# A change to a kernel

A Trainium2 kernel in raw Bass. Each change is traced through the code before it is run; then its result is given, and at the end why.

## The inputs

From the reference program:

~~~python
kernel_name = 'mk_metaformer_d4_conv_nhwc384_r4_c60a18'
~~~

The reference program's inputs, by name, type and shape:

~~~text
x: float32 [16, 16, 16, 96]
L0_conv_Wqkv: float32 [96, 288]
L0_conv_bqkv: float32 [288]
L0_conv_Wm: float32 [96, 96]
L0_conv_bm: float32 [96]
L0_conv_rel_table: float32 [49, 3]
L0_ffn_W1: float32 [384, 96]
L0_ffn_b1: float32 [384]
L0_ffn_W2: float32 [96, 384]
L0_ffn_b2: float32 [96]
L1_conv_w_qkv: float32 [96, 288]
L1_conv_w_out: float32 [96, 96]
L1_conv_b_out: float32 [96]
L1_ffn_gate_w: float32 [96, 4]
L1_ffn_gate_b: float32 [4]
L1_ffn_w1: float32 [4, 96, 384]
L1_ffn_b1: float32 [4, 384]
L1_ffn_w2: float32 [4, 384, 96]
L1_ffn_b2: float32 [4, 96]
L2_conv_w_pw1: float32 [96, 192]
L2_conv_star_scale: float32 [1]
L2_conv_star_bias: float32 [1]
L2_conv_w1: float32 [2, 8, 24, 24]
L2_conv_b1: float32 [2, 8, 24]
L2_conv_w2: float32 [2, 8, 24, 24]
L2_conv_b2: float32 [2, 8, 24]
L2_conv_w_pw2: float32 [192, 96]
L2_ffn_gate_w: float32 [96, 4]
L2_ffn_gate_b: float32 [4]
L2_ffn_w1: float32 [4, 96, 384]
L2_ffn_b1: float32 [4, 384]
L2_ffn_w2: float32 [4, 384, 96]
L2_ffn_b2: float32 [4, 96]
L3_conv_pwconv1_w: float32 [96, 192]
L3_conv_act1_scale: float32 [1]
L3_conv_act1_bias: float32 [1]
L3_conv_fc1_w: float32 [96, 24]
L3_conv_mlp_scale: float32 [1]
L3_conv_mlp_bias: float32 [1]
L3_conv_fc2_w: float32 [24, 768]
L3_conv_complex_weights: float32 [14, 8, 4, 2]
L3_conv_pwconv2_w: float32 [192, 96]
L3_ffn_gate_w: float32 [96, 4]
L3_ffn_gate_b: float32 [4]
L3_ffn_w1: float32 [4, 96, 384]
L3_ffn_b1: float32 [4, 384]
L3_ffn_w2: float32 [4, 384, 96]
L3_ffn_b2: float32 [4, 96]
~~~

## The kernel

This version passes the check below. Parts that the changes do not touch are left out, as marked.

~~~python
import numpy as np
import concourse.bass as bass
from concourse import mybir
from contextlib import ExitStack
F32 = mybir.dt.float32
F32R = mybir.dt.float32r
ALU = mybir.AluOpType
ACT = mybir.ActivationFunctionType
AX = mybir.AxisListType
P = 128
IMGS, HW, C = 16, 16, 96
TOK = IMGS * HW * HW
TILES = TOK // P
GT = 4
GROUPS = TILES // GT
GTOK = GT * P
HEADS, DH = 3, 32
QSCALE = DH ** -0.5
HID, EXP = 384, 4
# ... lines 20 to 31 left out
FG = 5
# ... lines 33 to 36 left out
def program(nc, a, out):
    ctx = ExitStack()
    with ctx:
        def sb(name, shape, dt=F32):
            return ctx.enter_context(nc.sbuf_tensor(name, shape, dt))
        def sem(name):
            return ctx.enter_context(nc.semaphore(name))
        PS = ctx.enter_context(nc.psum_tensor("PS", [P, 8, 512], F32))
        def bank(i, n=512, rows=P):
            return PS[0:rows, i, 0:n]
        TB = bank(7, 512, C)
        GP = PS[:, 4, EXP * C:EXP * C + GT * 2 * EXP]
        X = sb("X", [P, TILES * C])
# ... lines 50 to 71 left out
        qT = sb("qT", [P, GTOK])
        V = sb("V", [P, GT, C])
        SC = sb("SC", [P, GT * HEADS * 64])
        mx = sb("mx", [P, HEADS * GT])
# ... lines 76 to 115 left out
        H = [sb(f"H{i}", [P, CK, GTOK]) for i in range(2)]
# ... lines 117 to 140 left out
        hflat = [H[i][:, :, :].rearrange("p a b -> p (a b)") for i in range(2)]
        WID = (2 * P, MED)
        R, HH = ([hflat[0][:, o:o + GT * w].rearrange("p (t m) -> p t m", t=GT) for w in WID] for o in (0, 1024))
        XP = [hflat[0][:, o:o + 1152].rearrange("p (c i r n) -> p c i r n", c=2, i=2, r=2) for o in (2048, 3200)]
        O1 = hflat[0][:, 4352:4352 + 1152].rearrange("p (q n) -> p q n", q=4)
        Z = hflat[1][:, 4608:4608 + 1152].rearrange("p (c i r n) -> p c i r n", c=2, i=2, r=2)
        CL = hflat[1][:, 0:1152].rearrange("p (c n) -> p c n", c=2)
        ZX = hflat[1][:, 1152:2304].rearrange("p (c n) -> p c n", c=2)
        XF = [hflat[0][0:C, o:o + 1024].rearrange("p (c r i f) -> p c r i f", c=2, r=2, i=2) for o in (2048, 3200)]
        HA = hflat[0][:, 4352:4352 + GT * MED].rearrange("p (t m) -> p t m", t=GT)
        OF = [hflat[1][:, o:o + 1024].rearrange("p (c i n) -> p c i n", c=2, i=2) for o in (2304, 3840)]
        PF3 = hflat[1][:, 3456:3456 + 384].rearrange("p (i n) -> p i n", i=2)
        OU = hflat[1][:, 2304:2304 + 1152].rearrange("p (c i r n) -> p c i r n", c=2, i=2, r=2)
        PA = [hflat[1][:, o:o + GT * HEADS * 32] for o in (3072, 3456)]
        kT = hflat[0][:, 4608:4608 + HEADS * GTOK].rearrange("p (h t) -> p h t", h=HEADS)
        Y1 = [hflat[1][:, o:o + CH * FT * P].rearrange("p (c n) -> p c n", c=CH) for o in (0, CH * FT * P)]
        FX = hflat[1][:, 2 * CH * FT * P:2 * CH * FT * P + FT * C].rearrange("p (t c) -> p t c", t=FT)
# ... lines 158 to 164 stand in the diff
        cwx = sb("cwx", [112, 2 * NF])
        RB = sb("RB", [112, 3, 2 * HF])
        CW = Y2[0:NF].rearrange("p t c -> p (t c)")[:, 0:8 * HF]
        CWS = sb("CWS", [P, 8 * HF], F32R)
        fc1 = sb("fc1", [C, 24])
# ... lines 170 to 182 left out
        MA = hflat[1][0:C, 0:1024].rearrange("p (q r n) -> p q r n", q=4, r=2)
        MB = hflat[1][0:C, 1152:2176].rearrange("p (q r n) -> p q r n", q=4, r=2)
        xin, x_first, watt, wffn, wmoe, wfft = (sem(n) for n in ("xin", "x_first", "watt", "wffn", "wmoe", "wfft"))
        ms_p, ms_v, split_v = (sem(n) for n in ("ms_p", "ms_v", "split_v"))
# ... lines 187 to 189 left out
        tp_pe, hi_a, lo_v, xt_used = (sem(n) for n in ("tp_pe", "hi_a", "lo_v", "xt_used"))
        xu = [sem(f"x_updated{i}") for i in range(8)]
        q_pe, k_pe, q_a, k_a, v_a, s_pe, sc_r, sc_a, mx_v, sub_v, exp_a = (
            sem(n) for n in ("q_pe", "k_pe", "q_a", "k_a", "v_a", "s_pe", "sc_r", "sc_a", "mx_v", "sub_v", "exp_a"))
        ptp_pe, pt_a, pt_v, tr_v, pv_pe, sum_v, rcp_v, nrm_v, ot_a, wo_pe = (
            sem(n) for n in ("ptp_pe", "pt_a", "pt_v", "tr_v", "pv_pe", "sum_v", "rcp_v", "nrm_v", "ot_a", "wo_pe"))
# ... lines 196 to 223 left out
        def xt(g, t):
            return X[:, ds(g * (GT * C) + t * C, C)]
        def xg(g):
            return X[:, ds(g * (GT * C), GT * C)]
        def walk(eng, body, first, lo, hi, last):
            for g in range(first, lo):
                body(g, g % 2)
            with eng.Fori(0, (hi + 1 - lo) // 2) as pair:
                body(2 * pair + lo, lo % 2)
                body(2 * pair + (lo + 1), 1 - lo % 2)
            for g in range(hi + 1, last + 1):
                body(g, g % 2)
        def has(g, n, least=0, most=GROUPS - 1):
            return not isinstance(g, int) or least <= g + n <= most
        HALF = (slice(0, P // 2), slice(P // 2, P))
        def after(eng, s, value):
            if not (isinstance(value, int) and value <= 0):
                eng.wait_ge(s, value)
# ... lines 242 to 250 stand in the diff
            walk(eng, body, first, 1, 4, GROUPS)
        def opening(g):
            return isinstance(g, int) and g == -1
        def closing(g, phase):
            return isinstance(g, int) and g == GROUPS - 1 and phase < 7
# ... lines 256 to 265 left out
        def eps_of(phase, n):
            return EPS[phase + 1] if isinstance(n, int) and n >= GROUPS else EPS[phase]
        @block.sync
        def _(sp):
            with nc.allow_non_contiguous_dma(reason="small weights"):
# ... lines 271 to 371 left out
            for g in range(GROUPS):
                sp.wait_ge(xu[7], g + 1)
                sp.dma_start(out[g * GTOK:(g + 1) * GTOK, :].rearrange("(i p) c -> p i c", p=P),
                             X[:, g * GT * C:(g + 1) * GT * C].rearrange("p (i c) -> p i c", c=C)).then_inc(stored, 16)
            sp.wait_ge(stored, 16 * GROUPS)
        @block.gpsimd
        def _(pool):
# ... lines 379 to 383 left out
            def normalise(m, eps, n, have, part, x, xn, turned, done):
# ... lines 385 to 389 left out
                pool.tensor_tensor(mdif[:, 0:n], stats[:, 0:n, 1], stats[:, 0:n, 4], ALU.subtract)
# ... lines 391 to 398 left out
                pool.tensor_tensor(xn, x, rows(mean), ALU.subtract).then_inc(part, 1)
# ... lines 400 to 405 left out
            def prep(phase, k, n):
                x = xg(n - GROUPS if isinstance(n, int) and n >= GROUPS else n)
                normalise(8 * k + n, eps_of(phase, n), GT, st_v, ag_p, x, XN[:], tp_pe, xn_p)
            def attention(phase, k):
# ... lines 410 to 416 stand in the diff
                    if has(g, 3, 2, PREPS[phase]):
                        prep(phase, k, g + 3)
                    if has(g, 0):
                        pool.wait_ge(gate_v, NGV * b + NGV)
                        after(pool, xu[phase], g)
                        pool.tensor_tensor(GB, G[:].unsqueeze(3).to_broadcast([P, GT, EXP, C]),
                                           B2[e][:].unsqueeze(1).to_broadcast([P, GT, EXP, C]), ALU.mult).then_inc(gb_p, 1)
                        pool.wait_ge(gb_p, n + 1)
                        pool.tensor_tensor(GB[:, :, 0:2, :], GB[:, :, 0:2, :], GB[:, :, 2:4, :], ALU.add).then_inc(gb_p, 1)
                        pool.wait_ge(gb_p, n + 2)
                        pool.tensor_tensor(GB[:, :, 0, :], GB[:, :, 0, :], GB[:, :, 1, :], ALU.add).then_inc(gb_p, 1)
                    if has(g, 1):
                        pool.wait_ge(gate_v, NGV * (b + 1) + 4)
                        pool.tensor_tensor(ex[:, :, :].rearrange("p t e -> p (t e)"), euler[:],
                                           dl[:, :, :].rearrange("p t e -> p (t e)"), ALU.pow).then_inc(gexp_p, 1)
                    if has(g, 0):
                        pool.wait_ge(gb_p, n + 3)
                        pool.wait_ge(comb_v, 4 * b + 4)
                        x = xg(g).rearrange("p (t c) -> p t c", t=GT)
                        pool.tensor_tensor(x, x, GB[:, :, 0, :], ALU.add).then_inc(xu[phase], 1)
# ... lines 437 to 483 left out
        def _(act):
# ... lines 485 to 496 left out
            def prep_hi(m, p, ups=None):
# ... lines 498 to 502 left out
                act.activation(XH[p][0:C, :], turned(m), ACT.Copy).then_inc(hi_a, 1)
            def ffn_hi(q):
                act.wait_ge(ft_pe, q + 1)
                act.activation(FH[0:C, :].rearrange("p (u n) -> p u n", u=2), PS[0:C, FT_BANKS[min(q, 1)], 0:3 * P], ACT.Copy)\
                   .then_inc(fh_a, 1)
            def attention(phase, ka):
                bs = 32 if ka == 0 else 64
                def body(g, p):
                    n, m = 8 * ka + g, 8 * ka + g
                    if ka == 0 and isinstance(g, int) and g == GROUPS - 1:
                        ffn_hi(0)
                    if has(g, 0) and ka == 1:
                        after(act, pv_pe, n)
                        for u in range(2):
                            act.wait_ge(ptp_pe, 2 * g + u + 1)
                            act.activation(PTC[:, u * 6 * bs:(u + 1) * 6 * bs], bank(u, 6 * bs), ACT.Copy).then_inc(pt_a, 1)
                    if has(g, 1):
                        act.wait_ge(sub_v, n + 2)
                        act.activation(SC[:, 0:GT * HEADS * bs], SC[:, 0:GT * HEADS * bs], ACT.Exp).then_inc(exp_a, 1)
                    if has(g, 0):
                        act.wait_ge(pv_pe, n + 1)
# ... lines 524 to 530 stand in the diff
                    if has(g, 2) and not (ka == 1 and isinstance(g, int) and g == -2):
# ... lines 532 to 543 stand in the diff
                    if ka == 0 and isinstance(g, int) and g == -2:
                        prep_hi(1, 1)
                    if has(g, 1):
                        act.wait_ge(xt_used, m + 2)
# ... lines 548 to 554 stand in the diff
                ins = act.activation(kT[C:P, h, :].rearrange("p (r j) -> p r j", j=32),
                                     BI[C:P, h, :].unsqueeze(1).to_broadcast([P - C, GTOK // 32, 32]), ACT.Copy)
            ins.then_inc(bias_a, 1)
            prep_hi(0, 0)
            attention(0, 0)
# ... lines 560 to 566 left out
            def ffn_out(q):
                act.wait_ge(fd_pe, 2 * q + 2)
                after(act, xu[1], q)
                act.activation(Y2[:].rearrange("p (u t) c -> p u (t c)", u=2), PS[:, 3:5, 0:3 * C], ACT.Copy).then_inc(y2_a, 1)
            ffn_y1(0)
            ffn_hi(1)
            for q in range(FG):
# ... lines 574 to 580 left out
                    ffn_out(q - 1)
                for c in range(CH):
                    act.wait_ge(cl_v, 3 * q + c + 1)
                    after(act, fd_pe, 2 * (q - 1))
                    act.activation(YH[q % 2][:, c, :], Y1[q % 2][:, c, :], ACT.Gelu, scale=qs[:, 0:1]).then_inc(ge_a, 1)
# ... lines 586 to 595 stand in the diff
            def moe(phase, k, e):
                def gelus(b, p, lo, hi):
                    for c in GELUS[lo:hi]:
                        act.wait_ge(up_pe, CK * b + c + 1)
                        after(act, dn_pe, 4 * b - 4)
                        act.activation(H[p][:, c, :], bank(UB[c]), ACT.Gelu, bias=B1[e][:, c:c + 1]).then_inc(gelu_a, 1)
                def body(g, p):
                    if has(g, 1):
                        gelus(8 * e + g + 1, 1 - p, 0, 3)
                    if has(g, 2, 2, PREPS[phase]):
                        prep_hi(8 * k + g + 2, p, CK * (8 * e + g + 1))
                    if has(g, 1):
                        gelus(8 * e + g + 1, 1 - p, 3, CK)
                    if closing(g, phase) and phase == 3:
                        mix_relu(0, 3, -1)
                        mix_square(-1)
                        mix_spectrum(-1, 1)
                    if closing(g, phase) and phase == 5:
                        complex_weights()
                        routing_relu(0, 4)
                        mix_relu(1, 5, -1)
                        mix_star(-1, 0)
                        mix_star(-1, 1)
                        routing_exp(0, 4)
                        mix_image(-1, 1, 0)
                        mix_image(-1, 1, 1)
                        for i in range(2):
                            routing_hi(i, i)
                moe_walk(act, body)
            def mix_relu(kc, k, g):
# ... lines 626 to 629 left out
                for i in range(2):
                    if i == 1:
                        act.wait_ge(xt_used, 8 * k + g + 2)
                    ts = slice(2 * i, 2 * i + 2)
                    act.activation(R[kc][:, ts, :], bank(h_bank(kc, g, i), 2 * WID[kc]).rearrange("p (t m) -> p t m", t=2), ACT.Relu)\
                       .then_inc(r_a, 1)
            def mix_star(g, i):
                ts = slice(2 * i, 2 * i + 2)
                act.wait_ge(r_a, 2 * (8 + g + 1) + i + 1)
                act.activation(R[1][:, ts, :], R[1][:, ts, :], ACT.Square).then_inc(sq_a, 1)
# ... lines 640 to 643 left out
            def mix_square(g):
                for i in range(2):
                    ts = slice(2 * i, 2 * i + 2)
                    act.wait_ge(r_a, 2 * (g + 1) + i + 1)
                    act.activation(R[0][:, ts, :], R[0][:, ts, :], ACT.Square).then_inc(sq2_a, 1)
            def mix_spectrum(g, p):
                for n, j in enumerate(BY_IMAGE):
# ... lines 651 to 653 left out
                    act.activation(XP[1 - p][:, c, i, :, :], bank(dft_bank(g, j), 2 * FR).rearrange("p (r n) -> p r n", r=2), ACT.Copy,
                                   scale=SBc[0][:, 0:1]).then_inc(dc_a, 1)
# ... lines 656 to 663 left out
            def mix_out(kc, g):
# ... lines 665 to 667 left out
                act.activation(PF3, PS[:, PBK, 0:4 * C].rearrange("p (i n) -> p i n", i=2), ACT.Copy).then_inc(ps_a, 2)
# ... lines 669 to 690 left out
            def routing_relu(i, n=2):
                w = n // 2
                act.wait_ge(f1_pe, i + w)
                act.activation(hr[:, 0:n], TB[0:24, 0:n], ACT.Relu, scale=1.0 / (HW * HW)).then_inc(rt_a, w)
# ... lines 695 to 707 left out
            def complex_weights():
                for j in range(4):
                    act.wait_ge(cw_pe, j + 1)
                    act.activation(CW[:, 2 * j * HF:2 * (j + 1) * HF], bank(CWB[j], 2 * HF, NF), ACT.Copy,
                                   scale=-1.0 if j == 3 else 1.0).then_inc(cw_a, 1)
# ... lines 713 to 738 left out
        def _(dve):
# ... lines 740 to 747 left out
            dve.memset(onesf[:], 1.0).then_inc(ms_v, 1)
            def halves(hi, lo, src, count):
                dve.tensor_copy(hi, src).then_inc(split_v, 1)
                dve.wait_ge(split_v, count + 1)
                dve.tensor_tensor(lo, src, hi.bitcast(F32), ALU.subtract).then_inc(split_v, 1)
            def prep_stats(m, n, prev, this):
                if isinstance(n, int) and n >= GROUPS:
                    dve.wait_ge(this, n - GROUPS + 1)
# ... lines 756 to 764 left out
            def prep_lo(m, p, pool=None):
                dve.wait_ge(hi_a, m + 1)
                dve.tensor_tensor(XL[p][0:C, :], turned(m), XH[p][0:C, :].bitcast(F32), ALU.subtract).then_inc(lo_v, 1)
                if pool is not None:
                    after(dve, f1_pe, pool - 1)
                    dve.tensor_reduce(pl[:, p, :], TB.rearrange("p (i n) -> p i n", i=2), AX.X, ALU.add).then_inc(pool_v, 1)
            def x6(q):
                return X[:, q * FT * C:(q + 1) * FT * C].rearrange("p (t c) -> p t c", t=FT)
# ... lines 773 to 777 left out
            def ffn_lo(q):
                dve.wait_ge(fh_a, q + 1)
                dve.tensor_tensor(FL[0:C, :].rearrange("p (u n) -> p u n", u=2), PS[0:C, FT_BANKS[min(q, 1)], 0:3 * P],
                                  FH[0:C, :].bitcast(F32).rearrange("p (u n) -> p u n", u=2), ALU.subtract)\
                   .then_inc(fl_v, 1)
            def first_max(q, c):
                dve.wait_ge(y1_a, 6 * q + 2 * c + 2)
                dve.tensor_reduce(am[:, 0, c:c + 1], Y1[q % 2][:, c, :], AX.X, ALU.max, apply_absolute_value=True).then_inc(ab_v, 1)
# ... lines 786 to 793 stand in the diff
                    if has(g, 3, 2, PREPS[phase]):
                        prep_stats(m + 3, g + 3, prev, upd)
                    if has(g, 2, 2, PREPS[phase]):
# ... lines 797 to 810 stand in the diff
                    if has(g, 1):
                        dve.wait_ge(exp_a, n + 2)
                        dve.tensor_reduce(sm[:], scv, AX.X, ALU.add).then_inc(sum_v, 1)
                        dve.wait_ge(sum_v, n + 2)
                        dve.reciprocal(rc[:], sm[:]).then_inc(rcp_v, 1)
                        dve.wait_ge(rcp_v, n + 2)
                        if ka == 1:
                            after(dve, ptp_pe, 2 * g + 2)
                            dve.tensor_tensor(PFC.rearrange("p (u j) -> p u j", j=bs), scv,
                                              rc[:].unsqueeze(2).to_broadcast([P, HEADS * GT, bs]), ALU.mult).then_inc(nrm_v, 1)
                        else:
                            dve.tensor_tensor(scv, scv, rc[:].unsqueeze(2).to_broadcast([P, HEADS * GT, bs]), ALU.mult)\
                               .then_inc(nrm_v, 1)
                            dve.wait_ge(nrm_v, n + 2)
                            after(dve, pv_pe, g)
                            dve.transpose(PA[1 - p], SC[:, 0:GT * HEADS * bs]).then_inc(tr_v, 1)
                    if ka == 0 and isinstance(g, int):
# ... lines 828 to 831 left out
                        if g == 5:
                            weight_signs()
                            dve.wait_ge(xn_p, 8)
                            dve.wait_ge(xu[0], 2)
# ... lines 836 to 838 left out
                            ffn_stats(1)
                            expert_weights(0)
                        if g == GROUPS - 1:
                            for c in range(CH):
                                first_max(0, c)
# ... lines 844 to 850 stand in the diff
                cols = slice(16 * k, 16 * k + 16)
                ins = dve.tensor_tensor(BI[C:P, :, cols], BI[C:P, :, cols], bm0[C:P, cols].unsqueeze(1).to_broadcast([P - C, HEADS, 16]), ALU.mult)
            ins.then_inc(bias_v, 1)
            dve.wait_ge(bias_v, 1)
            dve.tensor_tensor(BI[C:P], BI[C:P], bm1[C:P].unsqueeze(1).to_broadcast([P - C, HEADS, 32]), ALU.add).then_inc(bias_v, 1)
            dve.wait_ge(w_id, 16)
            dve.tensor_copy(qT[C:P, :].rearrange("p (r j) -> p r j", j=32),
                            ident[C:P, C:P].unsqueeze(1).to_broadcast([P - C, GTOK // 32, 32])).then_inc(bias_v, 1)
# ... lines 859 to 877 left out
            def weight_means():
                dve.wait_ge(wt_pe, 3)
                dve.tensor_scalar(gmean[:, 0:FG], bank(3, FG), 1.0 / (gs1 * C), None, ALU.mult)
                dve.tensor_scalar(gmean[:, 8:8 + FG], PS[:, 3, 16:16 + FG], 1.0 / (gs2 * HID), None, ALU.mult).then_inc(wt_v, 1)
# ... lines 882 to 902 left out
            def zero_rows(e, buffers):
                dve.wait_ge(dn_pe, 4 * GROUPS * (e + 1))
# ... lines 905 to 907 left out
            def mixer_weights():
# ... lines 909 to 912 left out
                dve.wait_ge(wfft, 16 * NWFFT)
                for i in range(2):
                    halves(PWh[i][:], PWl[i][:], PWr[i][:], MW + 3 * i)
                    w = BW1[:, :, 1, 0:64] if i == 0 else BW[1][64:P, :, 0:64]
                    if i == 0:
# ... lines 918 to 926 stand in the diff
            def second_row(r):
                dve.wait_ge(g2_pe, 2 * r + 1)
                dve.tensor_reduce(gmx[:, 1:2], PS[0:1, 7, 256:256 + P], AX.X, ALU.max).then_inc(gm2_v, 1)
            def second_scale(r):
                dve.wait_ge(g2_pe, 2 * r + 2)
                dve.tensor_scalar(qe[:, 1:2], PS[:, 7, 384:385], QEPS, 1.0 / QB, ALU.add, ALU.mult).then_inc(qs2_v, 1)
# ... lines 933 to 938 left out
                dve.scalar_tensor_tensor(x6(r), Y2[:], qs[:, 1:2], x6(r), ALU.mult, ALU.add).then_inc(xu[1], 1)
            ffn_stats(2)
            for q in range(FG):
# ... lines 942 to 956 left out
                dve.tensor_reduce(am1[:, 0:1], am[:, 0, 0:CH], AX.X, ALU.max).then_inc(gm1_v, 1)
# ... lines 958 to 960 left out
                dve.tensor_reduce(gmx[:, 0:1], PS[0:1, 7, 0:P], AX.X, ALU.max).then_inc(gm1_v, 1)
# ... lines 962 to 969 left out
                dve.tensor_scalar(qe[:, 0:1], PS[:, 7, P:P + 1], QEPS, 1.0 / QB, ALU.add, ALU.mult).then_inc(qs1_v, 1)
# ... lines 971 to 984 left out
            def gating_head(b, m, b_layer):
                dve.wait_ge(xt_used, m + 1)
                dve.tensor_tensor(gs[:], GP.rearrange("p (t e) -> p t e", t=GT),
                                  GBr[b_layer][:].unsqueeze(1).to_broadcast([P, GT, 2 * EXP]), ALU.add).then_inc(gate_v, 1)
# ... lines 989 to 992 left out
                dve.tensor_reduce(smx[:], sc, AX.X, ALU.max).then_inc(gate_v, 1)
                dve.wait_ge(gate_v, NGV * b + 3)
                dve.tensor_tensor(dl[:], sc, smx[:].unsqueeze(2).to_broadcast([P, GT, EXP]), ALU.subtract).then_inc(gate_v, 1)
            def gating_tail(b):
# ... lines 997 to 1001 left out
                dve.tensor_reduce(s0[:], ex[:], AX.X, ALU.add).then_inc(gate_v, 1)
# ... lines 1003 to 1009 left out
                dve.tensor_reduce(rk[:], cg[:], AX.X, ALU.add).then_inc(gate_v, 1)
# ... lines 1011 to 1013 left out
                dve.tensor_reduce(s1[:], me[:], AX.X, ALU.add).then_inc(gate_v, 1)
# ... lines 1015 to 1019 left out
                dve.tensor_tensor(G[:], me[:], s0[:].unsqueeze(2).to_broadcast([P, GT, EXP]), ALU.mult).then_inc(gate_v, 1)
# ... lines 1021 to 1031 left out
            def moe(phase, k, e, pool_next=False):
                def body(g, p):
                    b, m = 8 * e + g, 8 * k + g
                    if closing(g, phase):
                        prep_lo(m + 2, p, 1 if pool_next else None)
                        gating_tail(b)
                        combine(b, g, 0)
                        if phase == 5:
                            routing_star(0, 4)
                        combine(b, g, 1)
                        prep_stats(m + 3, 2 + GROUPS, None, xu[phase])
                        if phase == 5:
                            routing_max(0, 4)
                        for i in range(2):
                            mix_halves(0 if phase == 3 else 1, -1, i)
                        if phase == 5:
                            routing_norm(0, 4)
                        combine(b, g, 2)
                        combine(b, g, 3)
                        if phase == 5:
                            for i in range(2):
                                routing_out(i, i)
                            complex_weights()
                        return
                    if has(g, 3, 2, PREPS[phase]):
                        prep_stats(m + 3, g + 3, xu[phase - 1], xu[phase])
                    if has(g, 0):
                        gating_tail(b)
                        combine(b, g, 0)
                    if has(g, 2, 2, PREPS[phase]):
                        prep_lo(m + 2, p, g + 2 - GROUPS if pool_next and isinstance(g, int) and g + 2 >= GROUPS else None)
                    if has(g, 0):
                        combine(b, g, 1)
                    if has(g, 1):
                        gating_head(b + 1, m + 1, e)
                    if has(g, 0):
                        for t in range(2, GT):
                            combine(b, g, t)
                moe_walk(dve, body)
            def mix_halves(kc, g, i):
# ... lines 1072 to 1080 left out
                dve.tensor_tensor(o[:, 2 * i + 1, :], x[:, 2 * i, :], x[:, 2 * i + 1, :], ALU.subtract).then_inc(h_v, 1)
# ... lines 1082 to 1084 left out
            def mixer2(g, p):
# ... lines 1086 to 1088 left out
                if has(g, -1):
# ... lines 1090 to 1098 left out
                    dve.tensor_tensor(O[:, :, 1, 0:16], O[:, :, 1, 0:16], O[:, :, 1, 2 * HF:], ALU.subtract).then_inc(fold_v, 1)
# ... lines 1100 to 1119 left out
            def routing_max(i, n=2):
# ... lines 1121 to 1123 left out
                dve.tensor_reduce(lmx[:, :, 0:n], L.rearrange("p f c i -> p c i f"), AX.X, ALU.max).then_inc(rt_v, w)
# ... lines 1125 to 1127 left out
            def routing_norm(i, n=2):
                w = n // 2
                dve.wait_ge(le_a, i + w)
                dve.tensor_reduce(lsum[:, :, 0:n], le[:, :, :, 0:n].rearrange("p f c i -> p c i f"), AX.X, ALU.add).then_inc(rt_v, w)
# ... lines 1132 to 1135 left out
                dve.tensor_tensor(RTm[:, :, 0:n, :].rearrange("p c i f -> p f c i"), le[:, :, :, 0:n],
                                  lrc[:, :, 0:n].unsqueeze(1).to_broadcast([C, NF, 2, n]), ALU.mult).then_inc(rt_m, w)
            def routing_out(i, p):
                dve.wait_ge(rt_h, i + 1)
                dve.tensor_tensor(RT[p][32:32 + NF, :, :].rearrange("p q c -> p (q c)"), bank(route_bank(i), 4 * C, NF),
                                  RT[p][0:NF, :, :].rearrange("p q c -> p (q c)").bitcast(F32), ALU.subtract).then_inc(rt_x, 1)
            def complex_weights():
# ... lines 1143 to 1147 left out
                dve.tensor_tensor(CWS[64:64 + NF, :], CW[:], CWS[0:NF, :].bitcast(F32), ALU.subtract).then_inc(cw_v, 1)
# ... lines 1149 to 1191 left out
        def _(pe):
# ... lines 1193 to 1196 left out
            def terms(o, w, x, k, moving):
                wh, wl = w
                xh, xl = x
                for a, b, rows, first, last in ((wh, xh, k, True, False), (wh, xl, C, False, False), (wl, xh, k, False, True)):
                    ins = pe.matmul(o, a[0:rows], b[0:rows], start=first, stop=last) if moving else \
                        pe.matmul(o, b[0:rows], a[0:rows], start=first, stop=last)
                return ins
# ... lines 1204 to 1222 left out
            def weight_sums():
                pe.wait_ge(wt_v, 3)
                pe.matmul(PS[:, 3, 0:FG], onesf[0:C, :], gsum[0:C, 0:FG], start=True, stop=True)
                pe.matmul(PS[:, 3, 16:16 + FG], onesf[:], gsum2[:, 0:FG], start=True, stop=True).then_inc(wt_pe, 1)
# ... lines 1227 to 1240 left out
            def attention(phase, ka):
                def weights(i):
                    return WAh[ka][:, i * C:(i + 1) * C], WAl[ka][:, i * C:(i + 1) * C]
                k = C + 1 if ka == 0 else C
                bs = 32 if ka == 0 else 64
                def body(g, p):
                    n, m = 8 * ka + g, 8 * ka + g
                    more = has(g, 1)
                    if ka == 0 and isinstance(g, int) and g == GROUPS - 1:
                        pe.wait_ge(q_a, GROUPS)
                        pe.wait_ge(k_a, GROUPS)
                        pe.wait_ge(ot_a, GROUPS - 1)
                        ffn_turn(0)
                    if more:
                        pe.wait_ge(q_a, n + 2)
                        pe.wait_ge(k_a, n + 2)
                        if has(g, 0):
                            pe.wait_ge(sub_v, n + 1)
                        if isinstance(g, int) and g == -1:
# ... lines 1260 to 1290 stand in the diff
                            pe.wait_ge(xu[phase], g - 1)
# ... lines 1292 to 1306 stand in the diff
                            after(pe, ot_a, n)
                            if ka == 0:
                                pe.wait_ge(wt_v, 5)
                        for t in range(GT):
                            if ka == 1:
# ... lines 1312 to 1318 stand in the diff
                                    keys = slice(q * bs, (q + 1) * bs)
                                    for h in range(HEADS):
                                        rows = slice(h * DH, (h + 1) * DH)
                                        ins = pe.matmul(PS[rows, q, t * bs:(t + 1) * bs], V[keys, t, rows],
                                                        PA[p][keys, (t * HEADS + h) * bs:(t * HEADS + h + 1) * bs], start=True, stop=True)
                        ins.then_inc(pv_pe, 1)
                    if has(g, 2) and not (ka == 1 and isinstance(g, int) and g == -2):
# ... lines 1326 to 1332 stand in the diff
                                pe.wait_ge(ot_a, n + 1)
                            terms(bank(0, 512, C), weights(0), x, k, True).then_inc(q_pe, 1)
                    if ka == 0 and isinstance(g, int) and g == -2:
                        weight_turns()
                        prep_turn(1)
                    if more and not (ka == 1 and isinstance(g, int) and g == -1):
                        xh, xl = XH[1 - p], XL[1 - p]
                        if has(g, -1):
                            pe.wait_ge(xu[phase], g)
                        for t in range(GT):
                            ts = slice(t * P, (t + 1) * P)
                            ins = terms(PS[:, VW, t * C:(t + 1) * C], weights(2), (xh[:, ts], xl[:, ts]), k, False)
                        ins.then_inc(xt_used, 1)
                    if ka == 0 and isinstance(g, int) and g == -1:
                        weight_sums()
                    if has(g, 3, 2, PREPS[phase]):
                        prep_turn(m + 3, ka == 1 and has(g, 3))
                    if ka == 0 and isinstance(g, int) and g == GROUPS - 1:
                        pe.wait_ge(wt_v, 7)
# ... lines 1352 to 1358 stand in the diff
            pe.wait_ge(ms_v, 1)
            attention(0, 0)
            pe.wait_ge(xu[0], GROUPS)
            def down(q, t):
                if t == 0:
                    pe.wait_ge(ge_a, 3 * q + 3)
                    after(pe, y2_a, q)
                for rows in HALF:
                    pe.matmul(PS[rows, 3 + t // 3, (t % 3) * C:(t % 3 + 1) * C], onesf[:, rows], b2bc[:], start=True, stop=False)
                for c in range(CH):
                    for rows in HALF:
                        ins = pe.matmul(PS[rows, 3 + t // 3, (t % 3) * C:(t % 3 + 1) * C],
# ... lines 1371 to 1374 left out
            def second_max(r):
                pe.wait_ge(gm2_v, 2 * r + 1)
                pe.wait_ge(qs1_v, 2 * min(r + 2, FG) - 1)
                pe.transpose(PS[0:1, 7, 256:256 + P], am1[:, 1:2], ident[:]).then_inc(g2_pe, 1)
            def second_scale(r):
                pe.wait_ge(gm2_v, 2 * r + 2)
                pe.matmul(PS[:, 7, 384:385], onesf[0:1, :], gmx[:, 1:2], start=True, stop=True).then_inc(g2_pe, 1)
            def first_products():
                x = XH[0], XL[0]
                def weights(i):
                    return WAh[1][:, i * C:(i + 1) * C], WAl[1][:, i * C:(i + 1) * C]
                pe.wait_ge(lo_v, 9)
                pe.wait_ge(y1_a, 6 * FG)
                terms(bank(0, 512, C), weights(0), x, C, True).then_inc(q_pe, 1)
                terms(bank(1, 512, C), weights(1), x, C, True).then_inc(k_pe, 1)
                for t in range(GT):
                    ts = slice(t * P, (t + 1) * P)
# ... lines 1392 to 1394 left out
            for q in range(FG + 1):
                r, more, output = q - 2, q + 1 < FG, 0 < q
                if q == FG:
                    first_products()
                for t in range(FT):
# ... lines 1400 to 1406 left out
                    if t == 3:
# ... lines 1408 to 1414 left out
                        if q < FG:
                            pe.wait_ge(gm1_v, 2 * q + 1)
                            after(pe, qs2_v, 2 * r + 1)
                            pe.transpose(PS[0:1, 7, 0:P], am1[:, 0:1], ident[:]).then_inc(g1_pe, 1)
                    if t == 5 and q < FG:
                        pe.wait_ge(gm1_v, 2 * q + 2)
                        pe.matmul(PS[:, 7, P:P + 1], onesf[0:1, :], gmx[:, 0:1], start=True, stop=True).then_inc(g1_pe, 1)
# ... lines 1422 to 1429 left out
            def moe(phase, k, e, busy):
                def up(b, p, lo, hi, turned=None):
                    for c in range(lo, hi):
                        if isinstance(b, int) and b == 8 * e:
                            if c == busy:
                                pe.wait_ge(xu[phase - 1], GROUPS)
                            if c == 5:
                                pe.wait_ge(lo_v, 8 * k + 2)
                        if c == 11 and turned is not None:
                            pe.wait_ge(lo_v, turned)
                            if phase == 5 and isinstance(b, int) and b - 8 * e + 1 >= GROUPS:
                                pe.wait_ge(pool_v, b - 8 * e + 2 - GROUPS)
# ... lines 1442 to 1449 left out
                def gate(b, p):
                    after(pe, gate_v, NGV * b - NGV + 1)
                    for t in range(GT):
                        ts, o = slice(t * P, (t + 1) * P), 2 * t * EXP
# ... lines 1454 to 1456 left out
                def down(b, g, p, t):
                    Y = bank(4 + t % 2, EXP * C)
                    if t == 0:
                        if isinstance(g, int) and g == 0:
                            pe.wait_ge(xu[phase - 1], GROUPS)
# ... lines 1462 to 1471 left out
                def body(g, p):
                    b, m = 8 * e + g, 8 * k + g
                    if closing(g, phase):
                        prep_turn(m + 2, extra=(gelu_a, CK * (b + 1)))
                        if phase == 5:
                            complex_weights()
                        down(b, g, p, 0)
                        if phase == 5:
                            route_in(0, 0, 4)
                            pe.wait_ge(cw_a, 4)
                            mix_h(1, 5, -1, 1)
                        else:
                            pe.wait_ge(split_v, 14)
                            mix_h(0, 3, -1, 1)
                        down(b, g, p, 1)
                        if phase == 5:
                            route_logits(0, 4)
                        down(b, g, p, 2)
                        down(b, g, p, 3)
                        mix_dft(0 if phase == 3 else 1, -1)
                        if phase == 5:
                            route_turn(0, 4)
                        return
                    if has(g, 1):
                        pe.wait_ge(lo_v, m + 2)
                        pe.wait_ge(low_d[1 - p], 40 * (b + 1 - (1 - p)) + 80)
                        up(b + 1, 1 - p, 0, 6)
                    if has(g, 0):
                        down(b, g, p, 0)
                    if has(g, 2, 2, PREPS[phase]):
                        prep_turn(m + 2, extra=(gelu_a, CK * (b + 1) + (1 if has(g, 1) else 0)))
                    if has(g, 0):
                        down(b, g, p, 1)
                    if has(g, 1):
                        if has(g, 0):
                            pe.wait_ge(comb_v, 4 * b + 1)
                        gate(b + 1, 1 - p)
                        up(b + 1, 1 - p, 6, CK, m + 3 if has(g, 2, 2, PREPS[phase]) else None)
                    if has(g, 0):
                        if has(g, 1):
                            pe.wait_ge(gate_v, NGV * (b + 1) + 1)
                        down(b, g, p, 2)
                        down(b, g, p, 3)
                pe.wait_ge(row_d, 96 * (e + 1))
                moe_walk(pe, body)
            def mix_h(kc, k, g, p):
                m = 8 * k + g
                pe.wait_ge(lo_v, m + 2)
                for t in range(GT):
                    ts = slice(t * P, (t + 1) * P)
# ... lines 1522 to 1580 left out
            def mixer2(g, p):
# ... lines 1582 to 1588 left out
                if has(g, 0):
                    if isinstance(g, int) and g == 0:
                        pe.wait_ge(comb_v, 4 * GROUPS)
# ... lines 1592 to 1638 left out
            def mixer3(g, p):
                def weights(order):
                    for n in order:
                        pe.matmul(bank(WB[n], 8 * HF, C), RT[p][:, BY_IMAGE[n], :], CWS[:], start=True, stop=True).then_inc(w_pe, 1)
                if has(g, 1):
                    if has(g, 0):
                        pe.wait_ge(xf_a, 32 + 4 * g + 4)
                    if isinstance(g, int) and g == 0:
                        pe.wait_ge(comb_v, 8 * GROUPS)
# ... lines 1648 to 1664 left out
                if has(g, -1):
                    if not has(g, 0):
                        pe.wait_ge(xu[6], g - 1)
# ... lines 1668 to 1738 left out
    both = np.stack([inv2, inv2 * np.array([1, -1])[:, None, None]], 0)
# ... lines 1740 to 1744 left out
    rows = table[d[..., 0] * 7 + d[..., 1]].transpose(0, 2, 1)
# ... lines 1746 to 1759 left out
~~~

## The check

Each version is built for the chip and then run in the instruction-level simulator with its race detector on. The run must end, and the outputs must be finite and agree with the reference within bounds. A version can fail by a data race, a semaphore race, a deadlock, NaN or inf, wrong values, a read of memory that it has not written, or a refusal by the build. The simulator fills memory that was never written with NaN and refuses most reads of bytes that still belong to an earlier tile. The race detector takes semaphore waits and drains, with what follows from them, as order. Queue order serves between TensorE's matmuls and transposes, except in the row-tile case below; on another engine it does not order a compute instruction's write after an earlier compute instruction's read, whatever the distance. It also counts as data races, when nothing orders them, two engines on one PSUM bank and 32-partition quadrant, reads included; two matmuls from different row tiles of one tiling mode into one bank and quadrant; and two Pool instructions in which different Q7 cores both read or both write the same 16 partitions, the cores being counted from each operand's start partition. A wait on an engine's compute instruction covers its earlier compute instructions. Most reads of SBUF or PSUM bytes last written under another tensor's name are refused, padding included.

## Change 1, to the kernel above

~~~diff
--- before.py
+++ after.py
@@ -158,7 +158,8 @@
         FT_BANKS = (slice(0, 2), slice(5, 7))
         def turned(m):
             return bank(5 if isinstance(m, int) and m in (8, 9) else 7, 512, C)
-        KB, VW = (4, 1), 6
+        KB, QB1, VW = (4, 5), 4, 6
+        KT = hflat[0][:, 4608:4608 + GTOK]
         PFC = PF[:].rearrange("p h t j -> p (h t j)")[:, 0:GT * HEADS * 64]
         PTC = PT[:].rearrange("p h t -> p (h t)")[:, 0:GT * HEADS * 64]
         YH = [hflat[0][:, o:o + CH * FT * P].rearrange("p (c n) -> p c n", c=CH) for o in (0, CH * FT * P)]
@@ -242,9 +243,13 @@
         def scores(ka):
             if ka == 0:
                 return PS[:, 5:6, 0:GT * HEADS * 32].rearrange("p b (u t h j) -> p (b u) t h j", u=2, t=2, h=HEADS)
-            return PS[:, 2:4, 0:2 * HEADS * 64].rearrange("p u (t h j) -> p u t h j", t=2, h=HEADS)
-        def attention_walk(eng, body):
-            walk(eng, body, -2, 1, 4, GROUPS)
+            return PS[:, 2:5, 0:GT * 64].rearrange("p h (t j) -> p t h j", t=GT)
+        def attention_walk(eng, body, ka):
+            if ka == 0:
+                walk(eng, body, -2, 1, 4, GROUPS)
+            else:
+                for g in range(-2, GROUPS + 1):
+                    body(g, g % 2)
         def moe_walk(eng, body):
             walk(eng, body, -1, 1, 4, GROUPS - 1)
         def mixer_walk(eng, body, first):
@@ -410,7 +415,7 @@
                 def body(g, p):
                     if has(g, 3, 2, PREPS[phase]):
                         prep(phase, k, g + 3)
-                attention_walk(pool, body)
+                attention_walk(pool, body, k)
             def moe(phase, k, e):
                 def body(g, p):
                     b, n = 8 * e + g, 3 * (8 * e + g)
@@ -524,7 +529,7 @@
                         after(act, wo_pe, n)
                         if ka == 1:
                             act.activation(OT[0:C, :].rearrange("c (r w q) -> c w r q", w=2, q=8),
-                                           PS[0:C, 4:6, 0:GTOK // 2].rearrange("c w (r q) -> c w r q", q=8), ACT.Copy).then_inc(ot_a, 1)
+                                           PS[0:C, 0:2, 0:GTOK // 2].rearrange("c w (r q) -> c w r q", q=8), ACT.Copy).then_inc(ot_a, 1)
                         else:
                             act.activation(OT[0:C, :].rearrange("c (t q j) -> c q t j", t=GT, q=4),
                                            PS[0:C, 0:4, 0:GTOK // 4].rearrange("c q (t j) -> c q t j", t=GT), ACT.Copy).then_inc(ot_a, 1)
@@ -532,12 +537,15 @@
                         after(act, s_pe, n + 2)
                         if ka == 1:
                             act.wait_ge(q_pe, n + 3)
-                            act.activation(qT[0:C, :], bank(0, 512, C), ACT.Copy, scale=QSCALE).then_inc(q_a, 1)
+                            act.activation(qT[0:C, :], bank(QB1, 512, C), ACT.Copy, scale=QSCALE).then_inc(q_a, 1)
                         act.wait_ge(k_pe, n + 3)
-                        for h in range(HEADS):
-                            rows = slice(h * DH, (h + 1) * DH)
-                            ins = act.activation(kT[rows, h, :], PS[rows, KB[ka], :], ACT.Copy)
-                        ins.then_inc(k_a, 1)
+                        if ka == 1:
+                            act.activation(KT[0:C, :], bank(KB[1], 512, C), ACT.Copy).then_inc(k_a, 1)
+                        else:
+                            for h in range(HEADS):
+                                rows = slice(h * DH, (h + 1) * DH)
+                                ins = act.activation(kT[rows, h, :], PS[rows, KB[0], :], ACT.Copy)
+                            ins.then_inc(k_a, 1)
                         if ka == 0:
                             act.wait_ge(q_pe, n + 3)
                             act.activation(qT[0:C, :], bank(0, 512, C), ACT.Copy, scale=QSCALE).then_inc(q_a, 1)
@@ -548,7 +556,7 @@
                         act.activation(V[:].rearrange("p t c -> p (t c)"), bank(VW, GT * C), ACT.Copy).then_inc(v_a, 1)
                     if has(g, 3, 2, PREPS[phase]):
                         prep_hi(m + 3, 1 - p)
-                attention_walk(act, body)
+                attention_walk(act, body, ka)
             act.wait_ge(bias_v, 2)
             act.wait_ge(ms_v, 1)
             for h in range(HEADS):
@@ -586,10 +594,7 @@
             act.wait_ge(q_pe, 9)
             act.activation(qT[0:C, :], bank(0, 512, C), ACT.Copy, scale=QSCALE).then_inc(q_a, 1)
             act.wait_ge(k_pe, 9)
-            for h in range(HEADS):
-                rows = slice(h * DH, (h + 1) * DH)
-                ins = act.activation(kT[rows, h, :], PS[rows, 1, :], ACT.Copy)
-            ins.then_inc(k_a, 1)
+            act.activation(KT[0:C, :], bank(1, 512, C), ACT.Copy).then_inc(k_a, 1)
             ffn_out(FG - 1)
             prep_hi(9, 1)
             attention(2, 1)
@@ -786,8 +791,14 @@
             def attention(phase, ka, prev):
                 bs = 32 if ka == 0 else 64
                 scv = SC[:, 0:GT * HEADS * bs].rearrange("p (u j) -> p u j", j=bs)
-                scu = SC[:, 0:GT * HEADS * bs].rearrange("p (a v j) -> p a v j", a=2, j=bs)
-                S = scores(ka).rearrange("p u t h j -> p u (t h) j")
+                if ka == 0:
+                    scu = SC[:, 0:GT * HEADS * bs].rearrange("p (a v j) -> p a v j", a=2, j=bs)
+                    S = scores(0).rearrange("p u t h j -> p u (t h) j")
+                    top = mx[:].rearrange("p (u v) -> p u v", u=2)
+                else:
+                    scu = SC[:, 0:GT * HEADS * bs].rearrange("p (t h j) -> p t h j", t=GT, j=bs)
+                    S = scores(1)
+                    top = mx[:].rearrange("p (t h) -> p t h", t=GT)
                 upd = xu[phase]
                 def body(g, p):
                     n, m = 8 * ka + g, 8 * ka + g
@@ -797,14 +808,13 @@
                         prep_lo(m + 2, p)
                     if has(g, 1):
                         dve.wait_ge(s_pe, n + 2)
-                        dve.tensor_reduce(mx[:].rearrange("p (u v) -> p u v", u=2), S, AX.X, ALU.max).then_inc(mx_v, 1)
+                        dve.tensor_reduce(top, S, AX.X, ALU.max).then_inc(mx_v, 1)
                         dve.wait_ge(mx_v, n + 2)
                         if ka == 0:
                             after(dve, tr_v, g + 1)
                         else:
                             after(dve, nrm_v, n + 1)
-                        dve.tensor_tensor(scu, S, mx[:].rearrange("p (u v) -> p u v", u=2).unsqueeze(3)
-                                          .to_broadcast([P, 2, GT * HEADS // 2, bs]), ALU.subtract).then_inc(sub_v, 1)
+                        dve.tensor_tensor(scu, S, top.unsqueeze(3).to_broadcast(list(S.shape)), ALU.subtract).then_inc(sub_v, 1)
                     if has(g, -1):
                         dve.wait_ge(wo_pe, n)
                         dve.tensor_tensor(xg(g - 1), xg(g - 1), bank(6, GT * C), ALU.add).then_inc(upd, 1)
@@ -844,7 +854,7 @@
                     if ka == 1 and isinstance(g, int) and g == GROUPS:
                         mixer_weights()
                         expert_weights(1)
-                attention_walk(dve, body)
+                attention_walk(dve, body, ka)
             prep_stats(0, 0, (x_zero, 16), None)
             dve.wait_ge(w_bias, 48)
             for k in range(2):
@@ -918,9 +928,6 @@
                         dve.tensor_scalar(SBc[0][:, 2:3], SBc[0][:, 1:2], float(HW), None, ALU.mult)
                     dve.tensor_scalar(w, w, -1.0, None, ALU.mult).then_inc(split_v, 1)
             attention(0, 0, (xin, 16 * 3))
-            dve.wait_ge(xu[0], GROUPS)
-            dve.wait_ge(s_pe, GROUPS)
-            dve.memset(qT[C:P, :], 0.0).then_inc(ms_v, 1)
             def second_max(r):
                 dve.wait_ge(y2_a, r + 1)
                 dve.tensor_reduce(am1[:, 1:2], Y2[:], AX.XY, ALU.max, apply_absolute_value=True).then_inc(gm2_v, 1)
@@ -1260,31 +1267,28 @@
                             if ka == 0:
                                 pe.wait_ge(bias_v, 3)
                                 pe.wait_ge(bias_a, 1)
-                            else:
-                                pe.wait_ge(ms_v, 2)
                         for t in range(GT):
                             for w in range(P // bs):
                                 rows, ts = slice(w * bs, (w + 1) * bs), slice(t * P + w * bs, t * P + (w + 1) * bs)
-                                if ka == 1 and has(g, 0) and (t, w) == (GT - 1, 1):
-                                    pe.wait_ge(v_a, n + 1)
-                                    pe.wait_ge(nrm_v, n + 1)
-                                ins = pe.matmul(scores(ka)[rows, t // 2, t % 2], qT[:, ts], kT[:, :, ts], start=True, stop=True)
+                                if ka == 0:
+                                    ins = pe.matmul(scores(0)[rows, t // 2, t % 2], qT[:, ts], kT[:, :, ts], start=True, stop=True)
+                                else:
+                                    for h in range(HEADS):
+                                        hs = slice(h * DH, (h + 1) * DH)
+                                        ins = pe.matmul(scores(1)[rows, t, h], qT[hs, ts], KT[hs, ts], start=True, stop=True)
                         ins.then_inc(s_pe, 1)
                     if has(g, 0):
-                        if ka == 0 or not more:
-                            pe.wait_ge(v_a, n + 1)
+                        pe.wait_ge(v_a, n + 1)
                         if ka == 1:
-                            if not more:
-                                pe.wait_ge(nrm_v, n + 1)
-                                pe.wait_ge(q_a, n + 1)
-                                pe.wait_ge(k_a, n + 1)
+                            pe.wait_ge(nrm_v, n + 1)
+                            after(pe, ot_a, n)
                             for u in range(2):
                                 for v in range(2 * HEADS):
                                     for rows in HALF:
                                         o = (2 * HEADS * u + v) * bs
                                         ins = pe.matmul(PS[rows, u, v * bs:(v + 1) * bs], PFC[rows, o:o + bs], ident[rows, rows], start=True, stop=True)
                                 ins.then_inc(ptp_pe, 1)
-                        else:
+                        if ka == 0:
                             pe.wait_ge(tr_v, g + 1)
                     if has(g, -1):
                         if not has(g, 0):
@@ -1292,15 +1296,12 @@
                         pe.wait_ge(ot_a, n)
                         for t in range(GT):
                             for rows in HALF:
-                                if ka == 1 and has(g, 0) and (t, rows) == (GT - 1, HALF[1]):
-                                    pe.wait_ge(pt_a, 2 * g + 2)
                                 ins = pe.matmul(PS[rows, 6, t * C:(t + 1) * C], OT[:, t * P + rows.start:t * P + rows.stop],
                                                 WM[ka][:], start=True, stop=True)
                         ins.then_inc(wo_pe, 1)
                     if has(g, 0):
                         if ka == 1:
-                            if not has(g, -1):
-                                pe.wait_ge(pt_a, 2 * g + 2)
+                            pe.wait_ge(pt_a, 2 * g + 2)
                         elif isinstance(g, int) and g == GROUPS - 1:
                             pe.wait_ge(fl_v, 1)
                         if not has(g, -1):
@@ -1312,7 +1313,7 @@
                                 for w, keys in enumerate(HALF):
                                     for h in range(HEADS):
                                         rows = slice(h * DH, (h + 1) * DH)
-                                        ins = pe.matmul(PS[rows, 4 + w, t * bs:(t + 1) * bs], V[keys, t, rows],
+                                        ins = pe.matmul(PS[rows, w, t * bs:(t + 1) * bs], V[keys, t, rows],
                                                         PTC[keys, (t * HEADS + h) * bs:(t * HEADS + h + 1) * bs], start=True, stop=True)
                             else:
                                 for q in range(P // bs):
@@ -1326,7 +1327,8 @@
                         x = XH[p], XL[p]
                         pe.wait_ge(lo_v, m + 3)
                         if ka == 1:
-                            terms(bank(0, 512, C), weights(0), x, k, True).then_inc(q_pe, 1)
+                            pe.wait_ge(sub_v, n + 2)
+                            terms(bank(QB1, 512, C), weights(0), x, k, True).then_inc(q_pe, 1)
                         terms(bank(KB[ka], 512, C), weights(1), x, k, True).then_inc(k_pe, 1)
                         if ka == 0:
                             if has(g, 0):
@@ -1352,7 +1354,7 @@
                         pe.wait_ge(ot_a, GROUPS)
                         for j in range(6):
                             ffn_up(0, j)
-                attention_walk(pe, body)
+                attention_walk(pe, body, ka)
             pe.wait_ge(w_id, 16)
             prep_turn(0)
             pe.wait_ge(split_v, 2)
~~~

### Trace

1. The diff, in order.
 - Constants: `KB, QB1, VW = (4, 5), 4, 6`. For ka=1, K products go to bank 5 and q products to bank 4. `KT` is columns 4608:5120 of H0.
 - `scores(1)` becomes banks 2:5, one per head, 256 columns each. `attention_walk` takes `ka` and unrolls for ka=1.
 - Pool: only the walk call.
 - ACT: OT read from banks 0:2; q from bank 4; K as one copy into `KT[0:C]`; the same single copy in the prologue, from bank 1.
 - DVE: score view [P,4,3,64] and `top`; the `qT[C:P]` memset leaves with its `xu[0]` and `s_pe` waits and the `ms_v` increment.
 - PE: `ms_v` 2 wait gone; per-head score matmuls; new `ot_a` wait before the `ptp` products; v_a, nrm_v and pt_a waits moved; PV into banks 0/1; new `sub_v` wait before q.

2. Score operands. `qT[hs, ts]` and `KT[hs, ts]` are 32 rows starting at 0, 32 or 64, on the same partitions, with 64 columns. Output `scores(1)[rows, t, h]` is [64,64] at partition 0 or 64, bank 2+h, columns 64t. The start partitions are legal row and column positions in the Trainium skill's tiling section of the TensorE page. Both operands are F32.
 Can two row tiles meet in one bank and quadrant? Head h is row tile 32h and alone owns bank 2+h; w selects quadrants 0-1 or 2-3 from one row tile. No meeting.

3. Values. The old product contracted 128 rows over a `kT` with one head's rows per block. The new one contracts only that head's 32 rows. Rows 96:128 of qT and the other two `kT` blocks are no longer read for ka=1, so the zeroing memset has no remaining printed reader. `KT[0:C, :]` is written in full by ACT before `k_a`, which PE waits for, and its bytes belong to H0 under the same name. YH ends at 4608, so it does not overlap.

4. DVE views. S is "p h (t j) -> p t h j", shape [P,4,3,64], strides 64, 512, 1. That is three free dims, as the old [P,2,6,64] had. `top` is [P,4,3] from 12 values and broadcasts to S.shape. `scu` is ordered (t h j). `scv` and PFC use index t*3+h, and the PV slice `(t * HEADS + h) * bs` agrees. Only one tensor input is in PSUM.

5. Bank 4 through the loop.
 - Trip g=-1 (n=7): PE waits q_a 9 and k_a 9, writes group 0's scores into 2,3,4, and increments s_pe to 9. DVE reduces and subtracts, sub_v 9. PE then does `pe.wait_ge(sub_v, n + 2)` = 9 and writes q of group 1 into bank 4. ACT waits q_pe 10, reads bank 4, q_a 10.
 - Trip g=0: scores of group 1 wait q_a 10 and sub_v 9.
 - Trip g=5 (n=13): q of group 7 waits sub_v 15. Trip 6 waits q_a 16.
 Each writer follows the previous reader.

6. Who read bank 4 before trip -1? `ffn_out` reads `PS[:, 3:5, 0:3 * C]` in one activation, and the last one is issued after k_a 9, so k_a does not cover it. Is there a race? The wait that protects it, if not printed, lies in omitted lines 1422-1429. The old scores already wrote bank 3 on all partitions at this point, and the same activation covers banks 3 and 4. The removed `ms_v` 2 was posted before DVE's FFN loop, so it could not have supplied that order. Whatever orders bank 3 orders bank 4. No new exposure follows from printed lines.

7. Bank 5. `turned(9)` is in bank 5. K of group 1 at g=-1 comes after `pe.wait_ge(lo_v, m + 3)` = 10, that is `prep_lo(9)`, which itself waited hi_a 10. Both readers are done. Later K products come after k_a n+2 from the top of the body. With ints from the unroll, does `turned` pick bank 5 elsewhere? Attention preps have g+3 ≥ 2, so m ≥ 10 and bank 7. Closed.

8. Banks 0 and 1. `first_products` fills them; q_a 9 and k_a 9 are waited at g=-1. In body g: `ptp` after ot_a n; ACT copies to PTC, pt_a 2g+2; PE waits pt_a 2g+2; PV writes bank w; ACT reads banks 0:2, ot_a n+1; the next `ptp` waits for it.
 - g=0: ot_a 8 (ka=0), ptp_pe 2, pt_a 2, PV, ot_a 9.
 - g=1: ot_a 9.
 - g=7: ot_a 15, pt_a 16.
 Row tiles: PV keys of half w go only to bank w. `ptp` half-rows write their own quadrants. The two kinds are separated by pt_a or ot_a waits, so no cross-row-tile order is left to the queue.

9. Bank 6. V of group g is written in body g-1 for g ≥ 1, and wo of g-1 is written in body g. The old v_a wait sat inside the score loop; now `pe.wait_ge(v_a, n + 1)` stands before wo. At g=8 there is no new V, and v_a 16 was met at g=7. V products still wait `xu[phase]` g. The last trip's dropped waits q_a 16 and k_a 16 were already met at g=6.

10. Deadlock on the new waits? PE body g, after scores, needs v_a n+1 and nrm_v n+1. ACT posts that v_a at the end of body g-1, after xt_used. DVE posts that nrm_v in body g-1, after exp_a n+1, ptp_pe 2g and wo_pe n-1, all from PE bodies no later than g-1. The new sub_v n+2 needs s_pe n+2 (posted at the top of body g), nrm_v n+1 and, before it in DVE, `prep_lo(m+2)`, whose turn was made in body g-1. ACT's exp stands after its PTC copies, but sub does not depend on exp. The start of SC, OT and PFC reuse keeps its waits. No cycle.

11. The removed DVE waits `xu[0]` 8 and `s_pe` 8. Next is `ffn_stats(2)`, which reads tiles 12-17 (FT=6, from the six-tile copies), groups 3 and 4. Is the read still ordered after DVE's own writes to X? In body 6, `dve.wait_ge(nrm_v, n + 2)` = 8 is on a DVE instruction issued after the update of group 5, so the updates of groups 0-5 are covered. Groups 6 and 7 come later. By then, does DVE have another order? PE waits `xu[0]` 8 before `down`, and a DVE wait for PE work issued after that, such as `g1_pe` 1, descends from it. `ffn_stats` and the q-loop's first waits are partly omitted, so their own waits are not judged. The s_pe wait guarded the removed qT write.

12. Other ms_v waits: the printed ones ask for 1, still posted by `onesf`. Omitted lines are not judged.

13. After attention: wo of trip 8 waits ot_a 16, so banks 0 and 1 are free. Bank 4's last scores precede sub_v 16 and hence the nrm_v 16 that PE met at g=7; bank 5 is covered by k_a 16. The MoE gate's early write to bank 4 is safe.

14. Weighing: no printed line yields a fault. The riskiest new access is q into bank 4 over head 2's scores, closed by `pe.wait_ge(sub_v, n + 2)` and by q_a before the next scores. Remaining doubt lies in steps 6, 11 and 12, in omitted lines. The forecast is a pass.

Verdict before the run: it passes the check (chance of passing: 85 in 100).

### Result

The version passed the check. It also gave the right result on a Trainium2 chip.

## Why change 1 passed

A near version failed with a data race:

~~~text
PsumBankConflict: PSUM bank conflict (core 0): PE WRITE(PS) and the earlier Activation READ(PS) both use PSUM bank 6, partitions 0-31, and nothing orders them: the earlier instruction is Activation instruction #149 and engine PE is only synchronized with Activation instructions through #148.
Prior Instruction I-2455 : ACT Activation wait:S[xt_used]>=10 out=[dt.float32@V_set:[[384, 128], [1, 384]]] in=[dt.float32@PS_set+3072:[[4096, 128], [1, 384]], 0, 1, 0] func=ActivationFunctionType.Copy  update:S[v_a]++1
[cut]
~~~

From that version to this one:

~~~diff
--- before.py
+++ after.py
@@ -1279,7 +1279,6 @@
                         ins.then_inc(s_pe, 1)
                     if has(g, 0):
-                        if ka == 0:
-                            pe.wait_ge(v_a, n + 1)
-                        else:
+                        pe.wait_ge(v_a, n + 1)
+                        if ka == 1:
                             pe.wait_ge(nrm_v, n + 1)
                             after(pe, ot_a, n)
@@ -1303,5 +1302,4 @@
                     if has(g, 0):
                         if ka == 1:
-                            pe.wait_ge(v_a, n + 1)
                             pe.wait_ge(pt_a, 2 * g + 2)
                         elif isinstance(g, int) and g == GROUPS - 1:
~~~

The closest danger is PSUM bank 6. ACT copies V out of `bank(VW, GT * C)`, and PE then puts the `WM` products of the previous group into `PS[rows, 6, ...]`.

The old kernel waited for `v_a` inside the score loop, at `(GT - 1, 1)`. The change removes that and sets `pe.wait_ge(v_a, n + 1)` at the top of the `has(g, 0)` block, ahead of those products.

The near version waited there only for ka=0. For ka=1 it waited for `v_a` beside `pt_a`, after the products. Its message names ACT #149, `wait:S[xt_used]>=10`, which is the V copy of ACT body g=0 (m=8, m+2=10). That copy brings `v_a` to 10. PE body g=1 (n=9) writes bank 6 after `k_a` 11 and `ot_a` 9, both posted by ACT instructions issued before the copy. That fits "only synchronized with Activation instructions through #148", likely the `KT` copy. The PE writer is not identified by number; it is likely the first `WM` product of that body.

The rule, from the check and the message: two engines on one bank and quadrant need an order, reads included. The PSUM page of the Trainium skill also says such an overlap is a hardware error. In this version `v_a` 10 is met first.

The trace in hindsight. The forecast was right. Step 9 decided it: `pe.wait_ge(v_a, n + 1)` stands before the bank-6 products, the line whose displacement broke the near version. The last step instead ranked the bank-4 q write as riskiest; the near version's run does not test that one.

Step 9, "The last trip's dropped waits": they stood in trip 7, where `more` is false; the walk's last trip is 8. Step 10, "all from PE bodies": `exp_a` is incremented by ACT, after DVE's `sub_v`; the no-cycle conclusion still stands.

Steps 6, 11 and 12 rested partly on left-out lines. The simulator pass settles that no race or missing wait arose there in that run, and the chip run separately gave a right result.

To carry over. When waits are moved out of a matmul loop, find for each the next write to the PSUM bank its producer reads, and check that the wait still stands before that write, not only before the use of the copied data.
